# Latent cross-attention with rotary positions, then a tile-routed spline feed-forward layer

A Trainium2 kernel in raw Bass, and a series of changes to it. Each change is traced through the code, then its result is given.

The kernel runs `B` batches, the first and last written out separately and the middle ones in a `Fori` loop, and each batch walks groups of `HQ = 4` heads. The tensor engine forms scores, turned probabilities, attended values and output projections in the PSUM banks `psA` to `psD`, `psS` and `psT`; the scalar engine takes the high parts of the splits and the vector engine subtracts them for the low parts of queries, keys, values and attended values and adds projections into `acc`. SP loads activations and weights, partly through the two slots of `xs`, and stores results, while Pool prepares masks and, at the end, scatters the spline output with accumulating DMAs. The feed-forward steps of one batch are threaded through the heads of the next, and those of the last batch follow the loop. Every cross-engine order is a counted semaphore, with `Chain` counting a run of steps on one semaphore.

## The inputs

The reference program's inputs, by name, type and shape:

~~~text
x: float32 [8, 512, 1024]
ctx_2048: float32 [8, 512, 1024]
itok_BxS_0_1023: int32 [8, 512]
L0_xattn_W_kvc: float32 [1024, 256]
L0_xattn_W_dq: float32 [1024, 384]
L0_xattn_W_uq: float32 [384, 2048]
L0_xattn_W_qr: float32 [384, 1024]
L0_xattn_W_uk: float32 [256, 2048]
L0_xattn_W_kr: float32 [256, 64]
L0_xattn_W_uv: float32 [256, 2048]
L0_xattn_W_o: float32 [2048, 1024]
L0_ffn_ln_gamma: float32 [1024]
L0_ffn_ln_beta: float32 [1024]
L0_ffn_spline_bases: float32 [64, 16, 16]
L0_ffn_spline_slopes: float32 [64, 16, 16]
L0_ffn_output_scale: float32 [64]
~~~

## The kernel

This version passes the check below. Parts that the changes do not touch are left out, as marked.

~~~python
from contextlib import ExitStack
import concourse.bass as bass
from concourse import mybir
F32 = mybir.dt.float32
F32R = mybir.dt.float32r
BF16 = mybir.dt.bfloat16
I32 = mybir.dt.int32
U32 = mybir.dt.uint32
ALU = mybir.AluOpType
ACT = mybir.ActivationFunctionType
AX = mybir.AxisListType
P = 128
HALF = 512
LOOKBACK = 8
NEG = -1.0e30
BIG = 3.0e38
LN_EPS = 1e-5
ROUND = 8388608.0
GRID = 16
SLICE = 16
NT = 64
CLUSTERS = 8
def xattn_ffn_kernel(nc, x, ctx_in, seg, w_kvc, w_dq, w_uq, w_qr, w_uk, w_kr, w_uv, w_o,
                     gamma, beta, bases, slopes, oscale, cos_t, sin_t, out):
    B, T, D = x.shape
    KVC, QC = w_kvc.shape[1], w_dq.shape[1]
    R = w_kr.shape[1]
    HR = R // 2
    H = w_uq.shape[1] // P
    TT = T // P
    DB = D // P
    CB, QB = KVC // P, QC // P
    HQ = 4
    NQ = H // HQ
    SCALE = 1.0 / float(P + R) ** 0.5
    NTOK = B * T // P
# ... lines 37 to 39 left out
    CQ, DQ = 10, 14
    PAIRS = H // 2
    AN, BN, CN, DN = A0 + NQ * AQ, B0 + NQ * BQ, NQ * CQ, NQ * DQ
# ... lines 43 to 51 left out
    def pos_c(b, q, k):
        return b * CN + q * CQ + k
# ... lines 54 to 57 left out
    def pos_oc(b, q, pair, w):
        return pos_c(b, q, 2 + 4 * pair + w // 2)
    def pos_od(b, q, pair, w):
        return pos_d(b, q, 4 + 6 * pair + w // 2)
# ... lines 62 to 69 left out
    NF = 25
    NL = 5
    with ExitStack() as ctx:
        def sb(name, shape, dt=F32):
            return ctx.enter_context(nc.sbuf_tensor(name, shape, dt))
        def bank(name, dt=F32):
            return ctx.enter_context(nc.psum_tensor(name, [P, HALF], dt))
        def sem(name):
            return ctx.enter_context(nc.semaphore(name))
# ... lines 79 to 87 left out
        WO = [sb("w_o_pair_hi", [P, 2, D], F32R), sb("w_o_pair_lo", [P, 2, D], F32R)]
# ... lines 89 to 101 left out
        V = [sb("values_hi", [P, TT, HQ * P], F32R), sb("values_lo", [P, TT, HQ * P], F32R)]
        qh, ql = sb("q_hi", [P, T], F32R), sb("q_lo", [P, T], F32R)
        kh, kl = sb("k_hi", [P, T], F32R), sb("k_lo", [P, T], F32R)
        E = sb("exps_ring", [P, 2, T])
        Ph = [sb("probs_hi", [P, 2, T], F32R), sb("probs_lo", [P, 2, T], F32R)]
        PT = [sb("probsT_hi", [P, TT, T], F32R), sb("probsT_lo", [P, TT, T], F32R)]
# ... lines 108 to 207 left out
        oh_dram = nc.dram_tensor("onehot_scratch", [NTOK, P, NT], BF16).ap()
        ss_dram = nc.dram_tensor("slope_sign_scratch", [NT, SLICE], F32).ap()
# ... lines 210 to 230 left out
        def batches(eng, body):
            body(0, True, False)
            with eng.Fori(1, B - 1) as b:
                body(b, False, False)
            body(B - 1, False, True)
        block = ctx.enter_context(nc.Block())
        @block.sync
        def _(sp):
# ... lines 239 to 247 left out
            def load_xs(b, j):
                if j >= 2:
                    wait_apart(sp, fullT, b * TN + 2 * (j - 2) + 2)
                elif not (isinstance(b, int) and b == 0):
                    wait_apart(sp, s_wolo, 2 * PAIRS * b - 1 + j)
                src = x_t[b, j] if j < TT else c_t[b, j - TT]
                sp.dma_start(xs[:, j % 2, :], src).then_inc(s_xs[j % 2], 16)
# ... lines 255 to 283 left out
            def into(b, q, nxt):
                wait_apart(sp, s_sorted, b * NQ + q + 1)
                load_qr(nxt)
                for i in range(HQ - 1):
                    stack_head(b, q, i)
                wait_apart(sp, fullA, pos_a(b, q, 2))
                load_uq(q * HQ + 2, 0)
                wait_apart(sp, fullB, pos_b(b, q, 2))
                load_uk(q * HQ + 2, 0)
                if not (isinstance(b, int) and b == 0):
                    if not isinstance(q, int):
                        wait_apart(sp, s_f, ((b - 1) * TT + q) * NF)
                    wait_apart(sp, s_x1, 16 * TT * b)
                    sp.dma_start(fsel, o_t[b - 1, q] if isinstance(q, int) else
                                 o_t[b - 1, bass.ds(q, 1)].rearrange("a p d -> (a p) d")).then_inc(s_x1in, 16)
                stack_head(b, q, HQ - 1)
# ... lines 300 to 330 left out
            load_xs(0, 7)
            sp.dma_start(gb[:, :], gamma.rearrange("(a n) -> a n", a=1).broadcast_to([P, D])).then_inc(s_const, 16)
            sp.dma_start(bb[:, :], beta.rearrange("(a n) -> a n", a=1).broadcast_to([P, D])).then_inc(s_const, 16)
            for t in range(TT):
                sp.dma_start(acc[:, t, :], x_t[0, t]).then_inc(s_acc, 16)
            into(0, 0, 1)
            def ffn_stores(b, q):
                k = b * TT + q
                tile = bass.ds(q, 1)
                wait_apart(sp, s_fpool, k * 3 + 1)
                sp.dma_start(o_t[b, tile].rearrange("a p d -> (a p) d"), fy).then_inc(s_z, 16)
                wait_apart(sp, s_f, k * NF + 17)
                sp.dma_start(oh_dram[bass.ds(k, 1)].rearrange("a p t -> (a p) t"), oh[:, :]).then_inc(s_oh, 16)
            def body(b, first, last):
# ... lines 345 to 354 left out
                if not last:
# ... lines 356 to 358 left out
                    load_xs(b + 1, 6)
                    load_xs(b + 1, 7)
                    for t in range(TT):
                        ps_free, n = (freeC, pos_oc(b, NQ - 1, 1, TT + t)) if t % 2 == 0 else \
                                     (freeD, pos_od(b, NQ - 1, 1, TT + t))
                        wait_apart(sp, ps_free, n + 1)
                        sp.dma_start(o_t[b, t], acc[:, t, :]).then_inc(s_x1, 16)
                    into(b + 1, 0, 1)
                    wait_apart(sp, s_x1, 16 * TT * (b + 1))
                    for t in range(TT):
                        sp.dma_start(acc[:, t, :], x_t[b + 1, t]).then_inc(s_acc, 16)
            batches(sp, body)
            wait_apart(sp, fullA, B * AN)
            wait_apart(sp, fullB, B * BN)
            wait_apart(sp, fullC, B * CN)
            wait_apart(sp, fullD, B * DN)
            sp.dma_start(spl[:, 0, 0:256], bases.rearrange("t j g -> t (j g)")).then_inc(s_tab, 16)
            sp.dma_start(spl[:, 0, 256:512], slopes.rearrange("t j g -> t (j g)")).then_inc(s_tab, 16)
            sp.dma_start(tab[:, 2:3], oscale.rearrange("(t a) -> t a", a=1), allow_slow_non_contiguous=True)\
                .then_inc(s_tab, 16)
            for t in range(TT):
                ffn_stores(B - 1, t)
            wait_apart(sp, s_z, 16 * NTOK)
            wait_apart(sp, s_oh, 16 * NTOK)
            sp.dma_start(ohall, oh_dram.rearrange("k p t -> p k t")).then_inc(s_ohin, 16)
        @block.gpsimd
        def _(pool):
            n_set = [0]
            def setup(ins):
                n_set[0] += 1
                ins.then_inc(s_setup, 1)
                wait_apart(pool, s_setup, n_set[0])
            setup(pool.memset(idt, 0.0))
            setup(pool.affine_select(out=idt, in_=idt, compare_op=ALU.not_equal, fill=1.0,
# ... lines 393 to 403 left out
            pool.dma_start(sl[0:NT, :], slopes.rearrange("t j g -> t (j g)")).then_inc(s_sl, 16)
            wait_apart(pool, s_seta, 1)
            pool.dma_start(ss_dram, sgn64[0:NT, :]).then_inc(s_ssd, 16)
            wait_apart(pool, s_ssd, 16)
            pool.dma_start(ssf, ss_dram.rearrange("(a t) j -> a (t j)", a=1).broadcast_to([P, D]))\
                .then_inc(s_ssb, 16)
            wait_apart(pool, s_ssb, 16)
            setup(pool.tensor_copy(ssb[:, :], ssf))
            def masks(b, first):
                if not first:
                    wait_apart(pool, s_sm, b * H * TT)
                    for i in range(HQ):
                        wait_apart(pool, s_stack[i], 64 * b * NQ)
                pool.dma_start(segi[:, :], seg_v[b], allow_slow_non_contiguous=True).then_inc(s_seg, 16)
                wait_apart(pool, s_seg, 16 * (b + 1))
                c = Chain(pool, s_mask, b * NM)
# ... lines 420 to 498 left out
            for t in range(TT):
                ffn_norms(B - 1, t, acc[:, t, :])
                ffn_select(B - 1, t)
            wait_apart(pool, fullD, B * DN)
            wait_apart(pool, fullC, B * CN)
            wait_apart(pool, fullA, B * AN)
            wait_apart(pool, fullB, B * BN)
# ... lines 506 to 511 left out
            c.do(pool.tensor_copy(tab[:, 3:4], rampi[0:NT, 0:1]))
            rows = out.rearrange("b s (t j) -> (b s t) j", j=SLICE)
            wait_apart(pool, s_z, 16 * NTOK)
            for k in range(NTOK):
                if k % 8 == 0:
                    wait_apart(pool, s_gv, NG0 + (k // 8 + 1) * NGG)
                pool.indirect_dma_start(rows, bass.IndirectOffsetOnAxis(ap=idxi[:, k:k + 1], axis=0),
                                        fd[:, k, :], None, compute_op=ALU.add).then_inc(s_sc, 16)
            wait_apart(pool, s_sc, 16 * NTOK)
        @block.scalar
        def _(act):
            act.wait_ge(s_setv, 1)
            act.activation(sgn64[0:NT, :], ssum[0:NT, :], ACT.Sign).then_inc(s_seta, 1)
            def stage_turned(b, j, ctx_side):
                for half in range(2):
# ... lines 527 to 531 left out
                        act.wait_ge(s_z, 16 * (b - 1) * TT)
                    if k == 0 and isinstance(b, int) and b == 0:
                        act.wait_ge(s_setup, 11)
                        act.wait_ge(s_setup, 12)
                        act.wait_ge(s_ssd, 16)
                        act.wait_ge(s_setv, 7)
                    act.activation(xT[:, 4 * half:4 * half + 4, j * P:(j + 1) * P],
                                   psT[k % 2][:, :].rearrange("p (c n) -> p c n", c=4), ACT.Copy)\
                       .then_inc(freeT, 1)
            def down(ps, full, free, n, dst):
                act.wait_ge(full, n + 1)
                act.activation(dst, ps[:, :], ACT.Copy).then_inc(free, 1)
            def q_hi(b, q, i):
                act.wait_ge(fullA, pos_a(b, q, 1 + i) + 1)
                act.activation(qh[:, :], psA[:, :], ACT.Copy).then_inc(s_qhi, 1)
            def k_hi(b, q, i):
                act.wait_ge(fullB, pos_b(b, q, 1 + i) + 1)
                act.activation(kh[:, :], psB[:, :], ACT.Copy).then_inc(s_khi, 1)
            def values(b, q, kts=range(TT)):
                for kt in kts:
                    ps, full, free, n = ((psC, fullC, freeC, pos_c(b, q, kt // 2)) if kt % 2 == 0 else
                                         (psD, fullD, freeD, pos_d(b, q, kt // 2)))
                    act.wait_ge(full, n + 1)
                    act.activation(V[0][:, kt, :], ps[:, :], ACT.Copy).then_inc(s_vhi, 1)
# ... lines 556 to 558 left out
            def rope_hi(b, q, prev):
                act.wait_ge(s_rope, rope_base(b, q) + 4)
                if prev:
                    for i in range(HQ):
                        act.wait_ge(s_stack[i], 64 * (b * NQ + q))
                act.activation(rh[:, :, :], rr[:, :, :], ACT.Copy).then_inc(s_rhi, 1)
            def expo(b, q, i, qt):
                act.wait_ge(s_sm, tile_no(b, q, i, qt) + 1)
                act.activation(E[:, qt % 2, :], E[:, qt % 2, :], ACT.Exp, scale=-1.0,
                               bias=mx[:, i % 2, qt:qt + 1],
                               accum_out=rs[:, i % 2, qt:qt + 1]).then_inc(s_exp, 1)
            def probs_hi(b, q, i, qt, very_first):
                n = tile_no(b, q, i, qt)
                act.wait_ge(s_rinv, n + 1)
                if not very_first:
                    if qt < 2 and isinstance(q, int) and q == 0 and i == 0:
                        act.wait_ge(fullT, b * TN - 4 + 2 * qt + 2)
                    else:
                        act.wait_ge(fullT, pos_t(b, q, i, qt) - 2)
                act.activation(Ph[0][:, qt % 2, :], E[:, qt % 2, :], ACT.Copy,
                               scale=ri[:, i % 2, qt:qt + 1]).then_inc(s_prob, 1)
            def probs_turned(b, q, i, qt):
                for part in range(2):
                    act.wait_ge(fullT, pos_t(b, q, i, qt) + part + 1)
                    act.activation(PT[part][:, :, qt * P:(qt + 1) * P],
                                   psT[part][:, :].rearrange("p (c n) -> p c n", c=TT), ACT.Copy)\
                       .then_inc(freeT, 1)
            def attended(b, q, i):
                act.wait_ge(fullD, pos_av(b, q, i) + 1)
                act.activation(attn[0][:, i % 2, :], psD[:, :], ACT.Copy).then_inc(s_ahi, 1)
            def wo_hi(b, q, pair, j, very_first):
                n = (b * NQ + q) * 2 + pair
                act.wait_ge(s_wo[j], 16 * (n + 1))
                if not very_first:
                    act.wait_ge(fullC, pos_oc(b, q, 0, 8) if pair else pos_oc(b, q - 1, 1, 8))
                    act.wait_ge(fullD, pos_od(b, q, 0, 8) if pair else pos_od(b, q - 1, 1, 8))
                act.activation(WO[0][:, j, :], xs[:, j, :], ACT.Copy).then_inc(s_wohi, 1)
            def sign(b, t):
                act.wait_ge(s_f, (b * TT + t) * NF + 11)
                act.activation(fs, fx, ACT.Sign).then_inc(s_sign, 1)
            def prologue(b, first):
                for j in range(TT):
                    stage_turned(b, j, False)
                down(psA, fullA, freeA, b * AN, qc[:, 0, :])
                down(psB, fullB, freeB, b * BN, qc[:, 1, :])
                down(psA, fullA, freeA, b * AN + 1, qc[:, 2, :])
                stage_turned(b, 0, True)
                stage_turned(b, 1, True)
                stage_turned(b, 2, True)
                stage_turned(b, 3, True)
                rope_hi(b, 0, not first)
                down(psB, fullB, freeB, b * BN + 2, kvc[:, 0, :])
                down(psA, fullA, freeA, b * AN + 3, kvc[:, 1, :])
                k_rope_hi(b)
                q_hi(b, 0, 0)
                k_hi(b, 0, 0)
            prologue(0, True)
            def body(b, first, last):
                def head(q, i, q0, nxt=None):
                    vf = first and q0 and i == 0
                    if nxt is not None:
                        rope_hi(b, nxt, True)
                    expo(b, q, i, 0)
                    expo(b, q, i, 1)
                    probs_hi(b, q, i, 0, vf)
                    probs_hi(b, q, i, 1, vf)
                    if i > 0:
                        attended(b, q, i - 1)
                    elif not q0:
                        attended(b, q - 1, HQ - 1)
                    else:
                        values(b, 0, [1])
                    probs_turned(b, q, i, 0)
                    if i % 2 == 1:
                        wo_hi(b, q, i // 2, 0, first and q0 and i == 1)
                    expo(b, q, i, 2)
                    probs_hi(b, q, i, 2, False)
                    if q0 and i == 0:
                        values(b, 0, [2])
                    probs_turned(b, q, i, 1)
                    expo(b, q, i, 3)
                    if nxt is not None:
                        q_hi(b, nxt, 0)
                    elif i < HQ - 1:
                        q_hi(b, q, i + 1)
                    probs_hi(b, q, i, 3, False)
                    if q0 and i == 0:
                        values(b, 0, [3])
                    probs_turned(b, q, i, 2)
                    if nxt is not None:
                        k_hi(b, nxt, 0)
                    elif i < HQ - 1:
                        k_hi(b, q, i + 1)
                    probs_turned(b, q, i, 3)
                    if i % 2 == 1:
                        wo_hi(b, q, i // 2, 1, first and q0 and i == 1)
                    if i == 0 and not q0:
                        values(b, q)
                    if i == 0 and not first:
                        sign(b - 1, q)
# ... lines 659 to 670 left out
            for t in range(TT):
                sign(B - 1, t)
            act.wait_ge(s_z, 16 * NTOK)
            for g in range(NTOK // 4):
                act.wait_ge(s_g, 2 + g + 1)
# ... lines 676 to 678 left out
        def _(dve):
            dve.wait_ge(s_sl, 16)
            dve.tensor_reduce(ssum[0:NT, :], sl[0:NT, :].rearrange("p (j g) -> p j g", g=GRID), AX.X, ALU.add)\
               .then_inc(s_setv, 1)
            dve.wait_ge(s_wkr, 16)
            for c in range(2):
                dve.tensor_copy(wkra[:, :, c, :], wkr).then_inc(s_setv, 1)
                dve.tensor_scalar(wkrb[:, :, c, 0:HR], wkr[:, :, HR:R], -1.0, None, ALU.mult).then_inc(s_setv, 1)
                dve.tensor_copy(wkrb[:, :, c, HR:R], wkr[:, :, 0:HR]).then_inc(s_setv, 1)
            def norm_x(b, t):
                xt = xs[:, t % 2, :]
                dve.wait_ge(s_xs[t % 2], 16 * (b * TT + t // 2 + 1))
                c = Chain(dve, s_ln, (b * TT + t) * NL)
                for h in range(2):
                    c.do(dve.bn_stats(st[:, h, :], xt[:, h * HALF:(h + 1) * HALF]), wait=h == 1)
                c.do(dve.bn_aggr(mv[:, 0:2], st[:, :, :].rearrange("p a s -> p (a s)")))
                c.do(dve.tensor_scalar(mv[:, 2:3], mv[:, 1:2], LN_EPS, None, ALU.add), wait=False)
                dve.wait_ge(s_rstd, b * TT + t + 1)
                c.do(dve.tensor_scalar(xt, xt, mv[:, 0:1], mv[:, 3:4], ALU.subtract, ALU.mult))
                assert c.n == NL
            def rope_k(b):
                dve.wait_ge(s_rope, b * NR + 4)
                dve.wait_ge(s_rhi, b * (NQ + 1) + 1)
                dve.wait_ge(s_rlo, b * (NQ + 1) + 1)
                dve.wait_ge(fullA, b * AN + 5)
                dve.tensor_tensor(rt[:, 0, :], psA[:, :], cosT[:, :], ALU.mult).then_inc(freeA, 1)
                dve.wait_ge(fullB, b * BN + 4)
                dve.tensor_tensor(rt[:, 1, :], psB[:, :], sinT[:, :], ALU.mult).then_inc(freeB, 1)
                dve.wait_ge(freeA, b * AN + 5)
                dve.wait_ge(freeB, b * BN + 4)
                dve.tensor_tensor(rr[:, 0, :], rt[:, 0, :], rt[:, 1, :], ALU.add).then_inc(s_rope, 1)
            def rope_q(b, q):
                n = rope_no(b, q)
                c = Chain(dve, s_rope, rope_base(b, q))
                if not (isinstance(n, int) and n == 0):
                    dve.wait_ge(s_rope, rope_base(b, q))
                dve.wait_ge(fullA, pos_a(b, q, 0) + 1)
                c.do(dve.tensor_tensor(rt[:, 0, :], psA[:, :], cosT[:, :], ALU.mult), wait=False)
                dve.wait_ge(fullB, pos_b(b, q, 0) + 1)
                c.do(dve.tensor_tensor(rt[:, 1, :], psB[:, :], sinT[:, :], ALU.mult))
                if not (isinstance(n, int) and n == 0):
                    dve.wait_ge(s_rhi, n)
                    dve.wait_ge(s_rlo, n)
                c.do(dve.tensor_tensor(rr[:, 0, :], rt[:, 0, :], rt[:, 1, :], ALU.subtract))
                dve.tensor_tensor(rt[:, 0, :], psA[:, :], sinT[:, :], ALU.mult).then_inc(freeA, 1)
                dve.tensor_tensor(rt[:, 1, :], psB[:, :], cosT[:, :], ALU.mult).then_inc(freeB, 1)
                dve.wait_ge(freeA, pos_a(b, q, 0) + 1)
                dve.wait_ge(freeB, pos_b(b, q, 0) + 1)
                c.do(dve.tensor_tensor(rr[:, 1, :], rt[:, 0, :], rt[:, 1, :], ALU.add), wait=False)
            def q_lo(b, q, i):
                dve.wait_ge(s_qhi, b * H + q * HQ + i + 1)
                dve.tensor_tensor(ql[:, :], psA[:, :], qh[:, :].bitcast(F32), ALU.subtract)\
                   .then_inc(freeA, 1)
            def k_lo(b, q, i):
                dve.wait_ge(s_khi, b * H + q * HQ + i + 1)
                dve.tensor_tensor(kl[:, :], psB[:, :], kh[:, :].bitcast(F32), ALU.subtract)\
                   .then_inc(freeB, 1)
            def values_lo(b, q, kts=range(TT)):
                for kt in kts:
                    ps, free = (psC, freeC) if kt % 2 == 0 else (psD, freeD)
                    dve.wait_ge(s_vhi, (b * NQ + q) * TT + kt + 1)
                    dve.tensor_tensor(V[1][:, kt, :], ps[:, :], V[0][:, kt, :].bitcast(F32), ALU.subtract)\
                       .then_inc(free, 1)
            def mask_scores(b, q, i, qt, head0, very_first=False):
                n = tile_no(b, q, i, qt)
                if head0 and qt == 0:
                    dve.wait_ge(s_mask, (b + 1) * NM)
                if not very_first:
                    dve.wait_ge(s_plo, n - 1)
                wait_apart(dve, s_S, n + 1)
                dve.tensor_tensor_reduce(E[:, qt % 2, :], psS[qt % 2][:, :], mask[:, qt, :], -SCALE, BIG,
                                         ALU.add, ALU.min, mx[:, i % 2, qt:qt + 1]).then_inc(s_sm, 1)
            def invert(b, q, i, qt):
                dve.wait_ge(s_exp, tile_no(b, q, i, qt) + 1)
                dve.reciprocal(ri[:, i % 2, qt:qt + 1], rs[:, i % 2, qt:qt + 1]).then_inc(s_rinv, 1)
# ... lines 754 to 758 left out
            def attended_lo(b, q, i):
                dve.wait_ge(s_ahi, b * H + q * HQ + i + 1)
                dve.tensor_tensor(attn[1][:, i % 2, :], psD[:, :], attn[0][:, i % 2, :].bitcast(F32), ALU.subtract)\
                   .then_inc(freeD, 1)
            def add_out(b, q, pair, w, first_add=False):
                half, t = w // TT, w % TT
                if w % 2 == 0:
                    ps, full, free, n = psC, fullC, freeC, pos_oc(b, q, pair, w)
                else:
                    ps, full, free, n = psD, fullD, freeD, pos_od(b, q, pair, w)
                if first_add:
                    dve.wait_ge(s_acc, 16 * TT * (b + 1))
                dve.wait_ge(full, n + 1)
                a = acc[:, t, half * HALF:(half + 1) * HALF]
                dve.tensor_tensor(a, a, ps[:, :], ALU.add).then_inc(free, 1)
            def ffn_chunks(b, t, x1, tail):
                k = b * TT + t
                c = Chain(dve, s_f, k * NF)
                def stats_x():
                    if not tail:
                        wait_apart(dve, s_x1in, 16 * (k + 1))
                    elif t == 0:
                        dve.wait_ge(freeC, (b + 1) * CN)
                        dve.wait_ge(freeD, (b + 1) * DN)
                    for h in range(2):
                        c.do(dve.bn_stats(st2[:, h, :], x1[:, h * HALF:(h + 1) * HALF]), wait=h == 1)
                def aggregate_x():
                    c.do(dve.bn_aggr(mv2[:, 0:2], st2[:, :, :].rearrange("p a s -> p (a s)")))
                    c.do(dve.tensor_scalar(mv2[:, 2:3], mv2[:, 1:2], LN_EPS, None, ALU.add), wait=False)
                def norm():
                    dve.wait_ge(s_rstd2, 2 * k + 1)
# ... lines 790 to 792 left out
                def stats_norm():
                    for h in range(2):
                        c.do(dve.bn_stats(st2[:, h, :], fy[:, h * HALF:(h + 1) * HALF]), wait=h == 1)
                def aggregate_norm():
                    c.do(dve.bn_aggr(mv2[:, 4:6], st2[:, :, :].rearrange("p a s -> p (a s)")))
                    c.do(dve.tensor_scalar(mv2[:, 6:7], mv2[:, 5:6], LN_EPS, None, ALU.add), wait=False)
                def scale_in():
                    c.do(dve.scalar_tensor_tensor(out=fx, in0=fy, scalar=mv2[:, 4:5], in1=gb[:, :],
                                                  op0=ALU.subtract, op1=ALU.mult))
                def shift_in():
                    dve.wait_ge(s_rstd2, 2 * k + 2)
                    c.do(dve.scalar_tensor_tensor(out=fx, in0=fx, scalar=mv2[:, 7:8], in1=bb[:, :],
                                                  op0=ALU.mult, op1=ALU.add), wait=False)
                    assert c.n == 11
                def score_tiles():
                    dve.wait_ge(s_fpool, k * 3 + 2)
                    c.do(dve.tensor_reduce(ts[:, :], fs.rearrange("p (t j) -> p t j", j=SLICE), AX.X, ALU.add))
                def choose():
                    c.do(dve.tensor_reduce(cs[:, :], ts[:, :].rearrange("p (c t) -> p c t", c=CLUSTERS),
                                           AX.X, ALU.add))
                    wide = cs[:, :].rearrange("p (c a) -> p c a", a=1).broadcast_to([P, CLUSTERS, NT // CLUSTERS])
                    c.do(dve.scalar_tensor_tensor(out=key[:, :].rearrange("p (c t) -> p c t", c=CLUSTERS),
                                                  in0=wide, scalar=4096.0,
                                                  in1=tie[:, :].rearrange("p (c t) -> p c t", c=CLUSTERS),
                                                  op0=ALU.mult, op1=ALU.add))
                    c.do(dve.scalar_tensor_tensor(out=key[:, :], in0=ts[:, :], scalar=float(NT // CLUSTERS),
                                                  in1=key[:, :], op0=ALU.mult, op1=ALU.add))
                    c.do(dve.tensor_reduce(kmax[:, :], key[:, :], AX.X, ALU.max))
                    if not (isinstance(k, int) and k == 0):
                        dve.wait_ge(s_oh, z_before(k))
                    c.do(dve.tensor_scalar(oh[:, :], key[:, :], kmax[:, 0:1], None, ALU.is_equal), wait=False)
                    assert c.n == 17
                def take_slice():
                    xk = xsl[:, k, :]
                    wait_apart(dve, s_fpool, k * 3 + 3)
                    c.do(dve.tensor_reduce(xk, fsel.rearrange("p (t j) -> p j t", j=SLICE), AX.X, ALU.add))
                    c.do(dve.tensor_reduce(mm[:, 0:1], xk, AX.X, ALU.min), wait=False)
                    c.do(dve.tensor_reduce(mm[:, 1:2], xk, AX.X, ALU.max), wait=False)
                    c.do(dve.tensor_scalar(cand[:, 2, :], oh[:, :], 1.0, -BIG, ALU.subtract, ALU.mult))
                    c.do(dve.scalar_tensor_tensor(out=cand[:, 0, :], in0=oh[:, :], scalar=mm[:, 0:1],
                                                  in1=cand[:, 2, :], op0=ALU.mult, op1=ALU.add), wait=False)
                    c.do(dve.scalar_tensor_tensor(out=cand[:, 1, :], in0=oh[:, :], scalar=mm[:, 1:2],
                                                  in1=cand[:, 2, :], op0=ALU.mult, op1=ALU.subtract))
                    c.do(dve.tensor_tensor(run[:, 0, :], run[:, 0, :], cand[:, 0, :], ALU.min), wait=False)
                    c.do(dve.tensor_tensor(run[:, 1, :], run[:, 1, :], cand[:, 1, :], ALU.max))
                    assert c.n == NF
# ... lines 839 to 843 left out
            def prologue(b):
                rope_q(b, 0)
                rope_k(b)
                q_lo(b, 0, 0)
                k_lo(b, 0, 0)
            for t in range(TT):
                norm_x(0, t)
            dve.wait_ge(s_const, 64)
            dve.wait_ge(s_setup, 11)
            prologue(0)
            def body(b, first, last):
                def head(q, i, q0, nxt=None, ffn=None):
                    head0 = q0 and i == 0
                    vf = first and head0
                    adds = (q - 1, 1) if i == 0 and not q0 else (q, 0) if i == 2 else None
                    def piece(slot):
                        for part in (ffn[i][slot] if ffn else ()):
                            part()
                    def add(*ws):
                        for w in ws if adds else ():
                            add_out(b, adds[0], adds[1], w, q0 and w == 0)
                    if nxt is not None:
                        rope_q(b, nxt)
                    if i == HQ - 1:
                        add_out(b, q, 0, 6)
                        add_out(b, q, 0, 7)
                    mask_scores(b, q, i, 0, head0, vf)
                    mask_scores(b, q, i, 1, head0, vf)
                    invert(b, q, i, 0)
                    invert(b, q, i, 1)
# ... lines 874 to 923 left out
                        head(q, i, False, None, ffn)
                head(NQ - 1, HQ - 1, False)
                if not last:
                    norm_x(b + 1, 0)
                attended_lo(b, NQ - 1, HQ - 1)
                if not last:
                    norm_x(b + 1, 1)
                for t in range(TT):
                    add_out(b, NQ - 1, 1, 2 * t)
                    add_out(b, NQ - 1, 1, 2 * t + 1)
                    if t < 2 and not last:
                        norm_x(b + 1, t + 2)
                if not last:
                    prologue(b + 1)
            batches(dve, body)
            for t in range(TT):
                for step in ffn_chunks(B - 1, t, acc[:, t, :], True):
                    for slot in step:
                        for part in slot:
                            part()
            dve.wait_ge(s_g, 2)
            dve.wait_ge(s_tab, 48)
            c = Chain(dve, s_gv, 0)
            c.do(dve.tensor_reduce(tab[:, 0:1], psA[0:NT, 0:P], AX.X, ALU.min), wait=False)
            c.do(dve.tensor_reduce(tab[:, 1:2], psB[0:NT, 0:P], AX.X, ALU.max), wait=False)
            dve.wait_ge(s_g, 3 + NTOK // 4)
            def per_tile(v):
                return v.rearrange("p (k a) -> p k a", a=1).broadcast_to([P, NTOK, SLICE])
            c.do(dve.tensor_copy(fin, psC[:, 0:NTOK * 4].rearrange("p (k c) -> p k c", c=4)))
            c.do(dve.tensor_tensor(dena, fin[:, :, 1], fin[:, :, 0], ALU.subtract))
# ... lines 954 to 964 left out
            dve.wait_ge(s_iota, 6)
            c.do(dve.tensor_tensor(idxf, fin[:, :, 3], tokb, ALU.add))
            c.do(dve.tensor_copy(idxi, idxf))
            bs = bsel.rearrange("p m (k a j) -> p m k a j", a=2, j=SLICE)
            for m in range(4):
                rows = slice(m * 8, (m + 1) * 8)
                eq = eqb[:, (m % 2) * 2048:(m % 2 + 1) * 2048]
                cells = fg[:, rows, :].rearrange("p k (j a) -> p (k j) a", a=1)
                ramp = gramp.rearrange("p (a g) -> p a g", a=1).broadcast_to([P, 8 * SLICE, GRID])
                c.do(dve.tensor_tensor(eq.rearrange("p (k g) -> p k g", g=GRID),
                                       cells.broadcast_to([P, 8 * SLICE, GRID]), ramp, ALU.is_equal))
                for kk in range(8):
                    k = m * 8 + kk
                    ps = [psA, psB, psD, psS[0]][k % 4]
                    dve.wait_ge(s_gb, k + 1)
                    e = eq.rearrange("p (k j g) -> p k j g", j=SLICE, g=GRID)[:, kk, :, :]
                    pr = prod[:, k % 2, :].rearrange("p (a j g) -> p a j g", a=2, g=GRID)
                    for a in range(2):
                        ins = dve.tensor_tensor(pr[:, a], ps[:, a * 256:(a + 1) * 256]
                                                .rearrange("p (j g) -> p j g", g=GRID), e, ALU.mult)
                        if a == 0:
                            ins.then_inc(s_gv, 1)
                            c.n += 1
                        else:
                            ins.then_inc(s_gf, 1)
                    dve.wait_ge(s_gf, k + 1)
                    dve.wait_ge(s_gv, c.n)
                    c.do(dve.tensor_reduce(bsel[:, m, kk * 32:(kk + 1) * 32],
                                           prod[:, k % 2, :].rearrange("p (m g) -> p m g", g=GRID),
                                           AX.X, ALU.add), wait=False)
                dve.wait_ge(s_gv, c.n)
                c.do(dve.tensor_tensor(fd[:, rows], bs[:, m, :, 1, :], fl[:, rows], ALU.mult))
                c.do(dve.tensor_tensor(fd[:, rows], fd[:, rows], bs[:, m, :, 0, :], ALU.add))
                c.do(dve.tensor_tensor(fd[:, rows], fd[:, rows],
                                       fin[:, rows, 2].rearrange("p (k a) -> p k a", a=1)
                                       .broadcast_to([P, 8, SLICE]), ALU.mult), wait=False)
            assert c.n == NG, c.n
        @block.tensor
        def _(pe):
            def turn_stage(b, j, ctx_side):
# ... lines 1005 to 1007 left out
                else:
                    pe.wait_ge(s_ln, (b * TT + j + 1) * NL)
                for half in range(2):
                    k = 2 * jj + half
# ... lines 1012 to 1021 left out
            def down(ps, full, free, n, col):
                wait_free(free, n)
                for c in range(DB):
                    mm_ = pe.matmul(ps[:, :], wD[:, c, col * P:(col + 1) * P], xT[:, c, :],
                                    start=c == 0, stop=c == DB - 1)
                mm_.then_inc(full, 1)
# ... lines 1028 to 1056 left out
            def values(b, q, kts=range(TT)):
                pe.wait_ge(s_wuv, 16 * (b * NQ + q + 1))
                for kt in kts:
                    ps, full, free, n = ((psC, fullC, freeC, pos_c(b, q, kt // 2)) if kt % 2 == 0 else
                                         (psD, fullD, freeD, pos_d(b, q, kt // 2)))
                    wait_free(free, n)
                    for c in range(CB):
                        mm_ = pe.matmul(ps[:, :], kvc[:, c, kt * P:(kt + 1) * P], wuv[:, c, :],
                                        start=c == 0, stop=c == CB - 1)
                    mm_.then_inc(full, 1)
            def scores(b, q, i, qt, very_first):
# ... lines 1068 to 1083 left out
                if qt == 0:
                    pe.wait_ge(freeB, pos_b(b, q, 1 + i) + 1)
                pe.matmul(ps, qh[:, cols], kl[:, :], start=False, stop=True).then_inc(s_S, 1)
            def turn_probs(b, q, i, qt, part):
                pe.wait_ge(s_plo if part else s_prob, tile_no(b, q, i, qt) + 1)
                pe.wait_ge(freeT, pos_t(b, q, i, qt) + part - 1)
                for c in range(TT):
                    mm_ = pe.transpose(psT[part][:, c * P:(c + 1) * P].bitcast(F32R),
                                       Ph[part][:, qt % 2, c * P:(c + 1) * P], identr[:, :])
                mm_.then_inc(fullT, 1)
            def attend(b, q, i):
                pe.wait_ge(freeT, pos_t(b, q, i, TT - 1) + 2)
                if i == 0:
                    pe.wait_ge(freeC, pos_c(b, q, 2))
                pe.wait_ge(freeD, pos_av(b, q, i))
                for kt in range(TT):
                    for v, p in ((0, 0), (0, 1), (1, 0)):
                        mm_ = pe.matmul(psD[:, :], V[v][:, kt, i * P:(i + 1) * P], PT[p][:, kt, :],
                                        start=kt == 0 and v + p == 0, stop=kt == TT - 1 and v == 1)
                mm_.then_inc(fullD, 1)
            def out_proj(b, q, pair, w):
                half, t = w // TT, w % TT
                if w % 2 == 0:
                    ps, full, free, n = psC, fullC, freeC, pos_oc(b, q, pair, w)
                else:
                    ps, full, free, n = psD, fullD, freeD, pos_od(b, q, pair, w)
                if w == 0:
                    pe.wait_ge(s_wolo, 2 * ((b * NQ + q) * 2 + pair + 1))
                    pe.wait_ge(freeD, pos_od(b, q, pair, 0))
                pe.wait_ge(free, n)
                for i in range(2):
# ... lines 1115 to 1130 left out
            def into_heads(b):
# ... lines 1132 to 1135 left out
                keys(b, 0, 0)
            pe.wait_ge(s_setup, 4)
            for j in range(TT):
                turn_stage(0, j, False)
# ... lines 1140 to 1149 left out
                def head(q, i, q0, nxt=None):
                    vf = first and q0 and i == 0
                    outs = (q - 1, 1) if i == 0 and not q0 else (q, 0) if i == 2 else None
                    def project(*ws):
                        for w in ws if outs else ():
                            out_proj(b, outs[0], outs[1], w)
                    if nxt is not None:
                        rope_queries(b, nxt)
                    if i == HQ - 1:
                        out_proj(b, q, 0, 6)
                        out_proj(b, q, 0, 7)
                    scores(b, q, i, 0, vf)
                    scores(b, q, i, 1, vf)
                    if i > 0:
                        attend(b, q, i - 1)
                    elif not q0:
                        attend(b, q - 1, HQ - 1)
                    else:
                        values(b, 0, [1])
                    turn_probs(b, q, i, 0, 0)
                    scores(b, q, i, 2, vf)
                    turn_probs(b, q, i, 0, 1)
                    project(0, 1)
                    if q0 and i == 0:
                        values(b, 0, [2])
                    turn_probs(b, q, i, 1, 0)
                    scores(b, q, i, 3, vf)
                    turn_probs(b, q, i, 1, 1)
                    project(2, 3)
                    if q0 and i == 0:
                        values(b, 0, [3])
                    if nxt is not None:
                        queries(b, nxt, 0)
                    elif i < HQ - 1:
                        queries(b, q, i + 1)
                    turn_probs(b, q, i, 2, 0)
                    project(4)
                    turn_probs(b, q, i, 2, 1)
                    project(5)
                    if nxt is not None:
                        keys(b, nxt, 0)
                    elif i < HQ - 1:
                        keys(b, q, i + 1)
                    turn_probs(b, q, i, 3, 0)
                    if i == 0:
                        project(6)
                    turn_probs(b, q, i, 3, 1)
                    if i == 0:
                        project(7)
                    if i == 0 and not q0:
                        values(b, q)
# ... lines 1201 to 1227 left out
            batches(pe, body)
            pe.wait_ge(s_f, NTOK * NF)
            pe.wait_ge(freeA, B * AN)
            pe.wait_ge(freeB, B * BN)
# ... lines 1232 to 1234 left out
            for g in range(NTOK // 4):
# ... lines 1236 to 1239 left out
                mm_.then_inc(s_g, 1)
            pe.wait_ge(s_gv, 2)
            pe.wait_ge(s_iota, 6)
            pe.wait_ge(s_tab, 48)
            pe.wait_ge(s_ge, NTOK // 4)
            pe.wait_ge(freeC, B * CN)
            for k in range(NTOK):
                mm_ = pe.matmul(psC[:, k * 4:k * 4 + 4], ohT[:, k * P:(k + 1) * P], tab[:, :], start=True, stop=True)
            mm_.then_inc(s_g, 1)
            pe.wait_ge(freeD, B * DN)
            for k in range(NTOK):
                ps = [psA, psB, psD, psS[0]][k % 4]
                if k >= 4:
                    pe.wait_ge(s_gf, k - 3)
                pe.matmul(ps[:, :], ohT[:, k * P:(k + 1) * P], spl[:, 0, :],
                          start=True, stop=True).then_inc(s_gb, 1)
NM = 2 + 4 * 4
NR = 1 + 4 * 4
NG0, NGG = 2 + 15, 1 + 8 * 2 + 3
NG = NG0 + 4 * NGG
def wait_apart(eng, sem, n):
    eng.wait_ge(sem, n)
    if not isinstance(n, int):
        eng.sem_inc(AFTER[0], 1)
AFTER = []
class Chain:
    def __init__(self, eng, sem, base):
        self.eng, self.sem, self.base, self.n = eng, sem, base, 0
    def do(self, ins, wait=True):
        self.n += 1
        ins.then_inc(self.sem, 1)
        if wait:
            wait_apart(self.eng, self.sem, self.base + self.n)
_INS = ['x', 'ctx_2048', 'itok_BxS_0_1023', 'L0_xattn_W_kvc', 'L0_xattn_W_dq', 'L0_xattn_W_uq', 'L0_xattn_W_qr',
        'L0_xattn_W_uk', 'L0_xattn_W_kr', 'L0_xattn_W_uv', 'L0_xattn_W_o', 'L0_ffn_ln_gamma', 'L0_ffn_ln_beta',
        'L0_ffn_spline_bases', 'L0_ffn_spline_slopes', 'L0_ffn_output_scale']
_OUTS = [((8, 512, 1024), 'float32')]
def _rotary_tables(length, half):
# ... lines 1278 to 1282 left out
    return [_np.ascontiguousarray(_np.tile(f(ang).astype(_np.float32).T, (reps, 1))) for f in (_np.cos, _np.sin)]
def kernel(**inputs):
# ... lines 1285 to 1292 left out
    for name, a in data:
        arrays[f"in_{name}_dram"] = a
        args.append(nc.dram_tensor(f"in_{name}_dram", a.shape, _mybir.dt.from_np(a.dtype), kind="ExternalInput").ap())
    for i, (shape, dtype) in enumerate(_OUTS):
        dt = _mybir.dt.from_np(_np.dtype(dtype))
        args.append(nc.dram_tensor(f"out_{i}_dram", shape, dt, kind="ExternalOutput").ap())
# ... lines 1299 to 1303 left out
~~~

## The check

Each version is built for the chip and then run in the instruction-level simulator with its race detector on. The run must end, and the outputs must be finite and agree with the reference within bounds. A version can fail by a data race (a PSUM bank conflict among them), a semaphore race, a deadlock, NaN or inf, wrong values, a read of memory that it has not written, or a refusal by the build. The simulator fills memory that was never written with NaN and refuses most reads of bytes that still belong to an earlier tile.

## Change 1, to the kernel above

~~~diff
--- before.py
+++ after.py
@@ -359,9 +359,8 @@
                     load_xs(b + 1, 6)
                     load_xs(b + 1, 7)
                     for t in range(TT):
-                        ps_free, n = (freeC, pos_oc(b, NQ - 1, 1, TT + t)) if t % 2 == 0 else \
-                                     (freeD, pos_od(b, NQ - 1, 1, TT + t))
-                        wait_apart(sp, ps_free, n + 1)
+                        wait_apart(sp, freeC, pos_oc(b, NQ - 1, 1, 2 * t) + 1)
+                        wait_apart(sp, freeD, pos_od(b, NQ - 1, 1, 2 * t + 1) + 1)
                         sp.dma_start(o_t[b, t], acc[:, t, :]).then_inc(s_x1, 16)
                     into(b + 1, 0, 1)
                     wait_apart(sp, s_x1, 16 * TT * (b + 1))
@@ -618,6 +617,10 @@
                     vf = first and q0 and i == 0
                     if nxt is not None:
                         rope_hi(b, nxt, True)
+                    split_early = i == HQ - 1 and nxt is None
+                    if split_early:
+                        wo_hi(b, q, 1, 0, False)
+                        wo_hi(b, q, 1, 1, False)
                     expo(b, q, i, 0)
                     expo(b, q, i, 1)
                     probs_hi(b, q, i, 0, vf)
@@ -685,17 +688,20 @@
                 dve.tensor_copy(wkra[:, :, c, :], wkr).then_inc(s_setv, 1)
                 dve.tensor_scalar(wkrb[:, :, c, 0:HR], wkr[:, :, HR:R], -1.0, None, ALU.mult).then_inc(s_setv, 1)
                 dve.tensor_copy(wkrb[:, :, c, HR:R], wkr[:, :, 0:HR]).then_inc(s_setv, 1)
-            def norm_x(b, t):
+            def norm_stats(b, t):
                 xt = xs[:, t % 2, :]
                 dve.wait_ge(s_xs[t % 2], 16 * (b * TT + t // 2 + 1))
+                if not (isinstance(b, int) and b == 0 and t == 0):
+                    dve.wait_ge(s_ln, (b * TT + t) * NL)
                 c = Chain(dve, s_ln, (b * TT + t) * NL)
                 for h in range(2):
                     c.do(dve.bn_stats(st[:, h, :], xt[:, h * HALF:(h + 1) * HALF]), wait=h == 1)
                 c.do(dve.bn_aggr(mv[:, 0:2], st[:, :, :].rearrange("p a s -> p (a s)")))
                 c.do(dve.tensor_scalar(mv[:, 2:3], mv[:, 1:2], LN_EPS, None, ALU.add), wait=False)
+            def norm_x(b, t):
+                xt = xs[:, t % 2, :]
                 dve.wait_ge(s_rstd, b * TT + t + 1)
-                c.do(dve.tensor_scalar(xt, xt, mv[:, 0:1], mv[:, 3:4], ALU.subtract, ALU.mult))
-                assert c.n == NL
+                dve.tensor_scalar(xt, xt, mv[:, 0:1], mv[:, 3:4], ALU.subtract, ALU.mult).then_inc(s_ln, 1)
             def rope_k(b):
                 dve.wait_ge(s_rope, b * NR + 4)
                 dve.wait_ge(s_rhi, b * (NQ + 1) + 1)
@@ -761,7 +767,7 @@
                 dve.tensor_tensor(attn[1][:, i % 2, :], psD[:, :], attn[0][:, i % 2, :].bitcast(F32), ALU.subtract)\
                    .then_inc(freeD, 1)
             def add_out(b, q, pair, w, first_add=False):
-                half, t = w // TT, w % TT
+                half, t = w % 2, w // 2
                 if w % 2 == 0:
                     ps, full, free, n = psC, fullC, freeC, pos_oc(b, q, pair, w)
                 else:
@@ -777,9 +783,9 @@
                 def stats_x():
                     if not tail:
                         wait_apart(dve, s_x1in, 16 * (k + 1))
-                    elif t == 0:
-                        dve.wait_ge(freeC, (b + 1) * CN)
-                        dve.wait_ge(freeD, (b + 1) * DN)
+                    else:
+                        dve.wait_ge(freeC, pos_oc(b, NQ - 1, 1, 2 * t) + 1)
+                        dve.wait_ge(freeD, pos_od(b, NQ - 1, 1, 2 * t + 1) + 1)
                     for h in range(2):
                         c.do(dve.bn_stats(st2[:, h, :], x1[:, h * HALF:(h + 1) * HALF]), wait=h == 1)
                 def aggregate_x():
@@ -847,6 +853,7 @@
                 q_lo(b, 0, 0)
                 k_lo(b, 0, 0)
             for t in range(TT):
+                norm_stats(0, t)
                 norm_x(0, t)
             dve.wait_ge(s_const, 64)
             dve.wait_ge(s_setup, 11)
@@ -924,23 +931,27 @@
                         head(q, i, False, None, ffn)
                 head(NQ - 1, HQ - 1, False)
                 if not last:
+                    norm_stats(b + 1, 0)
                     norm_x(b + 1, 0)
+                    norm_stats(b + 1, 1)
                 attended_lo(b, NQ - 1, HQ - 1)
                 if not last:
                     norm_x(b + 1, 1)
                 for t in range(TT):
                     add_out(b, NQ - 1, 1, 2 * t)
+                    if t < 2 and not last:
+                        norm_stats(b + 1, t + 2)
                     add_out(b, NQ - 1, 1, 2 * t + 1)
                     if t < 2 and not last:
                         norm_x(b + 1, t + 2)
+                    if last:
+                        for step in ffn_chunks(b, t, acc[:, t, :], True):
+                            for slot in step:
+                                for part in slot:
+                                    part()
                 if not last:
                     prologue(b + 1)
             batches(dve, body)
-            for t in range(TT):
-                for step in ffn_chunks(B - 1, t, acc[:, t, :], True):
-                    for slot in step:
-                        for part in slot:
-                            part()
             dve.wait_ge(s_g, 2)
             dve.wait_ge(s_tab, 48)
             c = Chain(dve, s_gv, 0)
@@ -1102,7 +1113,7 @@
                                         start=kt == 0 and v + p == 0, stop=kt == TT - 1 and v == 1)
                 mm_.then_inc(fullD, 1)
             def out_proj(b, q, pair, w):
-                half, t = w // TT, w % TT
+                half, t = w % 2, w // 2
                 if w % 2 == 0:
                     ps, full, free, n = psC, fullC, freeC, pos_oc(b, q, pair, w)
                 else:
~~~

The change gives each add_out and out_proj pair one token tile, splits norm_x into norm_stats and norm_x, adds early wo_hi calls in the last head, and moves the tail ffn_chunks between the last add_out calls. Two things are to be checked: whether wo_hi splits each WO slot once per pair for s_wohi, and whether ffn_chunks' s_oh waits need no ffn_stores store held behind unfinished out_proj calls.

`split_early` holds where `i == HQ - 1 and nxt is None`, the last head of a batch, and there both `wo_hi(b, q, 1, 0, False)` and `wo_hi(b, q, 1, 1, False)` run ahead of `expo`. The two calls under `if i % 2 == 1` still stand and `i` is 3, so each slot is split twice and `s_wohi` gains four instead of two.

`NR = 1 + 4 * 4` counts one `rope_k` step and four groups of four `rope_q` steps, so with sixteen heads `PAIRS` is 8 and `load_xs(1, 0)` may refill slot 0 of `xs` at `s_wolo` 2*8-1 = 15, a count the first split of pair 7 already serves. The refill takes `s_xs[0]` from 64 to 80. The second `wo_hi` reads `xs[:, 0, :]` after waits on `s_wo[0]`, `fullC` and `fullD` only, so DMA and read are unordered.

In the last batch `ffn_stores(B - 1, t)` stands behind `fullC` at `B * CN`. That needs `out_proj` at w = 6, hence `add_out` at w = 4, now queued behind `ffn_chunks` for tile 1, whose rewrite of `oh` needs tile 0's store. That deadlock lies seven batches later; the race on `xs` ends batch 0.

Verdict: it fails with a data race.

Result: the version failed with a data race.

~~~text
RaceCondition: Single-core race (core 0)
READ(x_stage) without proper synchronization with prior op WRITE(x_stage) that updates x_in0 to 80, but this READ only waited on x_in0 >= 64. The prior op is SDMA packets on HWDGE queue of SP (qSPDynamicHW) engines 0,1,2,3,4,5,6,7,8,9,10,11,12,13,14,15 (#146 on engine 0).
Prior Instruction I-339 :  SP DMACopy wait:S[w_o_lo_done]>=15 out=[dt.float32@x_stage_set:[[2048, 128], [1, 1024]]] in=[dt.float32@in_x_dram_set+524288:[[1024, 128], [1, 1024]]] queue=qSPDynamicHW mode=Copy oob_is_err=True cce_op=AluOpType.bypass single_packet=False ant_dge_precooked=True  update:S[x_in0]+=16
[cut]
~~~

## Change 2, to the kernel above

~~~diff
--- before.py
+++ after.py
@@ -512,9 +512,8 @@
             c.do(pool.tensor_copy(tab[:, 3:4], rampi[0:NT, 0:1]))
             rows = out.rearrange("b s (t j) -> (b s t) j", j=SLICE)
             wait_apart(pool, s_z, 16 * NTOK)
+            wait_apart(pool, s_gv, NG)
             for k in range(NTOK):
-                if k % 8 == 0:
-                    wait_apart(pool, s_gv, NG0 + (k // 8 + 1) * NGG)
                 pool.indirect_dma_start(rows, bass.IndirectOffsetOnAxis(ap=idxi[:, k:k + 1], axis=0),
                                         fd[:, k, :], None, compute_op=ALU.add).then_inc(s_sc, 16)
             wait_apart(pool, s_sc, 16 * NTOK)
~~~

The change replaces the four per-group waits on s_gv in the final scatter loop with one wait for NG ahead of the loop. Two things are to be checked: whether the vector engine's increments bring s_gv to NG without needing anything the waiting Pool queue has yet to issue, and whether s_gv at NG implies that every row of fd and idxi is written.

`NG` is 17 + 4 * 20 = 97, and the replaced wait at k = 24 asked for `NG0 + 4 * NGG`, the same 97. Besides its own `s_gv`, the vector engine's printed closing waits name `s_g`, `s_tab`, `s_iota`, `s_gb` and `s_gf`. `s_gb` comes from tensor-engine matmuls, which from k = 4 wait on `s_gf`, raised by the vector engine's own products. Pool's `tab[:, 3:4]` copy stands above the wait. What the wait holds back is 32 scatters, which read `fd` and `idxi` and raise `s_sc`, awaited by Pool after its loop. The count therefore reaches 97 while Pool waits.

Each group adds one `is_equal`, eight counted products, eight reductions and three `fd` steps, which is 20, and `assert c.n == NG, c.n` fixes the total. A value of 97 thus needs every counted instruction, including the unwaited last multiply into `fd[:, rows]` and the `idxi` copy before the groups. The Trainium skill's page "PSUM — Partial Sum Buffer" states that an increment attached to an engine instruction fires on its completion, so all 32 rows are written before the first scatter.

Verdict: it passes the check.

Result: the version passed the check.

## Change 3, on top of change 2

~~~diff
--- before.py
+++ after.py
@@ -636,13 +636,13 @@
                         values(b, 0, [2])
                     probs_turned(b, q, i, 1)
                     expo(b, q, i, 3)
+                    probs_hi(b, q, i, 3, False)
+                    if q0 and i == 0:
+                        values(b, 0, [3])
                     if nxt is not None:
                         q_hi(b, nxt, 0)
                     elif i < HQ - 1:
                         q_hi(b, q, i + 1)
-                    probs_hi(b, q, i, 3, False)
-                    if q0 and i == 0:
-                        values(b, 0, [3])
                     probs_turned(b, q, i, 2)
                     if nxt is not None:
                         k_hi(b, nxt, 0)
@@ -760,7 +760,7 @@
                 dve.tensor_tensor(attn[1][:, i % 2, :], psD[:, :], attn[0][:, i % 2, :].bitcast(F32), ALU.subtract)\
                    .then_inc(freeD, 1)
             def add_out(b, q, pair, w, first_add=False):
-                half, t = w // TT, w % TT
+                half, t = w % 2, w // 2
                 if w % 2 == 0:
                     ps, full, free, n = psC, fullC, freeC, pos_oc(b, q, pair, w)
                 else:
@@ -776,9 +776,9 @@
                 def stats_x():
                     if not tail:
                         wait_apart(dve, s_x1in, 16 * (k + 1))
-                    elif t == 0:
-                        dve.wait_ge(freeC, (b + 1) * CN)
-                        dve.wait_ge(freeD, (b + 1) * DN)
+                    else:
+                        dve.wait_ge(freeC, pos_oc(b, NQ - 1, 1, 2 * t) + 1)
+                        dve.wait_ge(freeD, pos_od(b, NQ - 1, 1, 2 * t + 1) + 1)
                     for h in range(2):
                         c.do(dve.bn_stats(st2[:, h, :], x1[:, h * HALF:(h + 1) * HALF]), wait=h == 1)
                 def aggregate_x():
@@ -865,8 +865,9 @@
                         rope_q(b, nxt)
                     if i == HQ - 1:
                         add_out(b, q, 0, 6)
+                    mask_scores(b, q, i, 0, head0, vf)
+                    if i == HQ - 1:
                         add_out(b, q, 0, 7)
-                    mask_scores(b, q, i, 0, head0, vf)
                     mask_scores(b, q, i, 1, head0, vf)
                     invert(b, q, i, 0)
                     invert(b, q, i, 1)
@@ -946,6 +947,7 @@
             c.do(dve.tensor_reduce(tab[:, 0:1], psA[0:NT, 0:P], AX.X, ALU.min), wait=False)
             c.do(dve.tensor_reduce(tab[:, 1:2], psB[0:NT, 0:P], AX.X, ALU.max), wait=False)
             dve.wait_ge(s_g, 3 + NTOK // 4)
+            wide = [NTOK, SLICE]
             def per_tile(v):
                 return v.rearrange("p (k a) -> p k a", a=1).broadcast_to([P, NTOK, SLICE])
             c.do(dve.tensor_copy(fin, psC[:, 0:NTOK * 4].rearrange("p (k c) -> p k c", c=4)))
@@ -964,19 +966,17 @@
             dve.wait_ge(s_iota, 6)
             c.do(dve.tensor_tensor(idxf, fin[:, :, 3], tokb, ALU.add))
             c.do(dve.tensor_copy(idxi, idxf))
-            bs = bsel.rearrange("p m (k a j) -> p m k a j", a=2, j=SLICE)
-            for m in range(4):
-                rows = slice(m * 8, (m + 1) * 8)
-                eq = eqb[:, (m % 2) * 2048:(m % 2 + 1) * 2048]
-                cells = fg[:, rows, :].rearrange("p k (j a) -> p (k j) a", a=1)
-                ramp = gramp.rearrange("p (a g) -> p a g", a=1).broadcast_to([P, 8 * SLICE, GRID])
-                c.do(dve.tensor_tensor(eq.rearrange("p (k g) -> p k g", g=GRID),
-                                       cells.broadcast_to([P, 8 * SLICE, GRID]), ramp, ALU.is_equal))
-                for kk in range(8):
-                    k = m * 8 + kk
+            n0 = c.n
+            for g in range(2):
+                eq = eqb.rearrange("p (k g) -> p k g", g=GRID)
+                cells = fg[:, g * 16:(g + 1) * 16, :].rearrange("p k (j a) -> p (k j) a", a=1)
+                ramp = gramp.rearrange("p (a g) -> p a g", a=1).broadcast_to([P, 16 * SLICE, GRID])
+                c.do(dve.tensor_tensor(eq, cells.broadcast_to([P, 16 * SLICE, GRID]), ramp, ALU.is_equal))
+                for kk in range(16):
+                    k = g * 16 + kk
                     ps = [psA, psB, psD, psS[0]][k % 4]
                     dve.wait_ge(s_gb, k + 1)
-                    e = eq.rearrange("p (k j g) -> p k j g", j=SLICE, g=GRID)[:, kk, :, :]
+                    e = eqb.rearrange("p (k j g) -> p k j g", j=SLICE, g=GRID)[:, kk, :, :]
                     pr = prod[:, k % 2, :].rearrange("p (a j g) -> p a j g", a=2, g=GRID)
                     for a in range(2):
                         ins = dve.tensor_tensor(pr[:, a], ps[:, a * 256:(a + 1) * 256]
@@ -988,15 +988,16 @@
                             ins.then_inc(s_gf, 1)
                     dve.wait_ge(s_gf, k + 1)
                     dve.wait_ge(s_gv, c.n)
-                    c.do(dve.tensor_reduce(bsel[:, m, kk * 32:(kk + 1) * 32],
+                    c.do(dve.tensor_reduce(bsel[:, k // 8, (k % 8) * 32:(k % 8 + 1) * 32],
                                            prod[:, k % 2, :].rearrange("p (m g) -> p m g", g=GRID),
                                            AX.X, ALU.add), wait=False)
                 dve.wait_ge(s_gv, c.n)
-                c.do(dve.tensor_tensor(fd[:, rows], bs[:, m, :, 1, :], fl[:, rows], ALU.mult))
-                c.do(dve.tensor_tensor(fd[:, rows], fd[:, rows], bs[:, m, :, 0, :], ALU.add))
-                c.do(dve.tensor_tensor(fd[:, rows], fd[:, rows],
-                                       fin[:, rows, 2].rearrange("p (k a) -> p k a", a=1)
-                                       .broadcast_to([P, 8, SLICE]), ALU.mult), wait=False)
+            bs = bsel.rearrange("p m (k a j) -> p m k a j", a=2, j=SLICE)
+            fd4 = fd.rearrange("p (m k) j -> p m k j", m=4)
+            fl4 = fl.rearrange("p (m k) j -> p m k j", m=4)
+            c.do(dve.tensor_tensor(fd4, bs[:, :, :, 1, :], fl4, ALU.mult))
+            c.do(dve.tensor_tensor(fd4, fd4, bs[:, :, :, 0, :], ALU.add))
+            c.do(dve.tensor_tensor(fd, fd, per_tile(fin[:, :, 2]), ALU.mult), wait=False)
             assert c.n == NG, c.n
         @block.tensor
         def _(pe):
@@ -1254,8 +1255,7 @@
                           start=True, stop=True).then_inc(s_gb, 1)
 NM = 2 + 4 * 4
 NR = 1 + 4 * 4
-NG0, NGG = 2 + 15, 1 + 8 * 2 + 3
-NG = NG0 + 4 * NGG
+NG = 2 + 15 + 2 + 32 * 2 + 3
 def wait_apart(eng, sem, n):
     eng.wait_ge(sem, n)
     if not isinstance(n, int):
~~~

The change reorders q_hi, probs_hi, mask_scores and add_out, gives add_out a new mapping from w to half and token tile, and computes the closing spline selection in two groups of sixteen. Two things are to be checked: whether add_out and out_proj assign the same half and t to each w, and whether every read of eqb by the first group completes before the second group rewrites it.

`out_proj` keeps `half, t = w // TT, w % TT` with `TT = 4`, while `add_out` now has `half, t = w % 2, w // 2`. Over w = 0 to 7, `out_proj` produces (half, t) in the order (0,0), (0,1), (0,2), (0,3), (1,0), (1,1), (1,2), (1,3). `add_out` consumes them as (0,0), (1,0), (0,1), (1,1), (0,2), (1,2), (0,3), (1,3). Only w = 0 and w = 7 agree. At w = 4, for instance, the projection for half 1 of tile 0 is added into half 0 of tile 2 of `acc`. Both functions pick bank and position from `b`, `q`, `pair` and `w`, not from `half` or `t`, so every semaphore count still matches and the misplacement raises no race or stall.

`eqb` is read by two products per k. At kk = 15 of the first group, `dve.wait_ge(s_gf, k + 1)` asks for 16 and `dve.wait_ge(s_gv, c.n)` covers the other sixteen products. Both stand before the second `is_equal`, so that rewrite is ordered.

Six of eight projection blocks per head pair therefore land at the wrong tokens or columns, and the output carries wrong values.

Verdict: it gives wrong values.

Result: the version gave wrong values.

~~~text
output 0 (8, 512, 1024): relative error 7.862e-01 (under 2e-2 is asked for); farthest at (0, 380, 356): 39.47138977050781 for -7.837789535522461
~~~

## Change 4, on top of change 2

This one passes the check and is taken as given; later changes start from it.

~~~diff
--- before.py
+++ after.py
@@ -636,13 +636,13 @@
                         values(b, 0, [2])
                     probs_turned(b, q, i, 1)
                     expo(b, q, i, 3)
+                    probs_hi(b, q, i, 3, False)
+                    if q0 and i == 0:
+                        values(b, 0, [3])
                     if nxt is not None:
                         q_hi(b, nxt, 0)
                     elif i < HQ - 1:
                         q_hi(b, q, i + 1)
-                    probs_hi(b, q, i, 3, False)
-                    if q0 and i == 0:
-                        values(b, 0, [3])
                     probs_turned(b, q, i, 2)
                     if nxt is not None:
                         k_hi(b, nxt, 0)
@@ -807,12 +807,13 @@
                     dve.wait_ge(s_fpool, k * 3 + 2)
                     c.do(dve.tensor_reduce(ts[:, :], fs.rearrange("p (t j) -> p t j", j=SLICE), AX.X, ALU.add))
                 def choose():
-                    c.do(dve.tensor_reduce(cs[:, :], ts[:, :].rearrange("p (c t) -> p c t", c=CLUSTERS),
+                    by_cluster = {"c": CLUSTERS}
+                    c.do(dve.tensor_reduce(cs[:, :], ts[:, :].rearrange("p (c t) -> p c t", **by_cluster),
                                            AX.X, ALU.add))
                     wide = cs[:, :].rearrange("p (c a) -> p c a", a=1).broadcast_to([P, CLUSTERS, NT // CLUSTERS])
-                    c.do(dve.scalar_tensor_tensor(out=key[:, :].rearrange("p (c t) -> p c t", c=CLUSTERS),
+                    c.do(dve.scalar_tensor_tensor(out=key[:, :].rearrange("p (c t) -> p c t", **by_cluster),
                                                   in0=wide, scalar=4096.0,
-                                                  in1=tie[:, :].rearrange("p (c t) -> p c t", c=CLUSTERS),
+                                                  in1=tie[:, :].rearrange("p (c t) -> p c t", **by_cluster),
                                                   op0=ALU.mult, op1=ALU.add))
                     c.do(dve.scalar_tensor_tensor(out=key[:, :], in0=ts[:, :], scalar=float(NT // CLUSTERS),
                                                   in1=key[:, :], op0=ALU.mult, op1=ALU.add))
@@ -865,8 +866,9 @@
                         rope_q(b, nxt)
                     if i == HQ - 1:
                         add_out(b, q, 0, 6)
+                    mask_scores(b, q, i, 0, head0, vf)
+                    if i == HQ - 1:
                         add_out(b, q, 0, 7)
-                    mask_scores(b, q, i, 0, head0, vf)
                     mask_scores(b, q, i, 1, head0, vf)
                     invert(b, q, i, 0)
                     invert(b, q, i, 1)
@@ -946,6 +948,7 @@
             c.do(dve.tensor_reduce(tab[:, 0:1], psA[0:NT, 0:P], AX.X, ALU.min), wait=False)
             c.do(dve.tensor_reduce(tab[:, 1:2], psB[0:NT, 0:P], AX.X, ALU.max), wait=False)
             dve.wait_ge(s_g, 3 + NTOK // 4)
+            wide = [NTOK, SLICE]
             def per_tile(v):
                 return v.rearrange("p (k a) -> p k a", a=1).broadcast_to([P, NTOK, SLICE])
             c.do(dve.tensor_copy(fin, psC[:, 0:NTOK * 4].rearrange("p (k c) -> p k c", c=4)))
@@ -964,19 +967,17 @@
             dve.wait_ge(s_iota, 6)
             c.do(dve.tensor_tensor(idxf, fin[:, :, 3], tokb, ALU.add))
             c.do(dve.tensor_copy(idxi, idxf))
-            bs = bsel.rearrange("p m (k a j) -> p m k a j", a=2, j=SLICE)
-            for m in range(4):
-                rows = slice(m * 8, (m + 1) * 8)
-                eq = eqb[:, (m % 2) * 2048:(m % 2 + 1) * 2048]
-                cells = fg[:, rows, :].rearrange("p k (j a) -> p (k j) a", a=1)
-                ramp = gramp.rearrange("p (a g) -> p a g", a=1).broadcast_to([P, 8 * SLICE, GRID])
-                c.do(dve.tensor_tensor(eq.rearrange("p (k g) -> p k g", g=GRID),
-                                       cells.broadcast_to([P, 8 * SLICE, GRID]), ramp, ALU.is_equal))
-                for kk in range(8):
-                    k = m * 8 + kk
+            n0 = c.n
+            for g in range(2):
+                eq = eqb.rearrange("p (k g) -> p k g", g=GRID)
+                cells = fg[:, g * 16:(g + 1) * 16, :].rearrange("p k (j a) -> p (k j) a", a=1)
+                ramp = gramp.rearrange("p (a g) -> p a g", a=1).broadcast_to([P, 16 * SLICE, GRID])
+                c.do(dve.tensor_tensor(eq, cells.broadcast_to([P, 16 * SLICE, GRID]), ramp, ALU.is_equal))
+                for kk in range(16):
+                    k = g * 16 + kk
                     ps = [psA, psB, psD, psS[0]][k % 4]
                     dve.wait_ge(s_gb, k + 1)
-                    e = eq.rearrange("p (k j g) -> p k j g", j=SLICE, g=GRID)[:, kk, :, :]
+                    e = eqb.rearrange("p (k j g) -> p k j g", j=SLICE, g=GRID)[:, kk, :, :]
                     pr = prod[:, k % 2, :].rearrange("p (a j g) -> p a j g", a=2, g=GRID)
                     for a in range(2):
                         ins = dve.tensor_tensor(pr[:, a], ps[:, a * 256:(a + 1) * 256]
@@ -988,15 +989,16 @@
                             ins.then_inc(s_gf, 1)
                     dve.wait_ge(s_gf, k + 1)
                     dve.wait_ge(s_gv, c.n)
-                    c.do(dve.tensor_reduce(bsel[:, m, kk * 32:(kk + 1) * 32],
+                    c.do(dve.tensor_reduce(bsel[:, k // 8, (k % 8) * 32:(k % 8 + 1) * 32],
                                            prod[:, k % 2, :].rearrange("p (m g) -> p m g", g=GRID),
                                            AX.X, ALU.add), wait=False)
                 dve.wait_ge(s_gv, c.n)
-                c.do(dve.tensor_tensor(fd[:, rows], bs[:, m, :, 1, :], fl[:, rows], ALU.mult))
-                c.do(dve.tensor_tensor(fd[:, rows], fd[:, rows], bs[:, m, :, 0, :], ALU.add))
-                c.do(dve.tensor_tensor(fd[:, rows], fd[:, rows],
-                                       fin[:, rows, 2].rearrange("p (k a) -> p k a", a=1)
-                                       .broadcast_to([P, 8, SLICE]), ALU.mult), wait=False)
+            bs = bsel.rearrange("p m (k a j) -> p m k a j", a=2, j=SLICE)
+            fd4 = fd.rearrange("p (m k) j -> p m k j", m=4)
+            fl4 = fl.rearrange("p (m k) j -> p m k j", m=4)
+            c.do(dve.tensor_tensor(fd4, bs[:, :, :, 1, :], fl4, ALU.mult))
+            c.do(dve.tensor_tensor(fd4, fd4, bs[:, :, :, 0, :], ALU.add))
+            c.do(dve.tensor_tensor(fd, fd, per_tile(fin[:, :, 2]), ALU.mult), wait=False)
             assert c.n == NG, c.n
         @block.tensor
         def _(pe):
@@ -1254,8 +1256,7 @@
                           start=True, stop=True).then_inc(s_gb, 1)
 NM = 2 + 4 * 4
 NR = 1 + 4 * 4
-NG0, NGG = 2 + 15, 1 + 8 * 2 + 3
-NG = NG0 + 4 * NGG
+NG = 2 + 15 + 2 + 32 * 2 + 3
 def wait_apart(eng, sem, n):
     eng.wait_ge(sem, n)
     if not isinstance(n, int):
~~~

## Change 5, on top of change 4

~~~diff
--- before.py
+++ after.py
@@ -531,9 +531,6 @@
                         act.wait_ge(s_z, 16 * (b - 1) * TT)
                     if k == 0 and isinstance(b, int) and b == 0:
                         act.wait_ge(s_setup, 11)
-                        act.wait_ge(s_setup, 12)
-                        act.wait_ge(s_ssd, 16)
-                        act.wait_ge(s_setv, 7)
                     act.activation(xT[:, 4 * half:4 * half + 4, j * P:(j + 1) * P],
                                    psT[k % 2][:, :].rearrange("p (c n) -> p c n", c=4), ACT.Copy)\
                        .then_inc(freeT, 1)
@@ -598,6 +595,9 @@
             def prologue(b, first):
                 for j in range(TT):
                     stage_turned(b, j, False)
+                if first:
+                    act.wait_ge(s_setv, 1)
+                    act.activation(sgn64[0:NT, :], ssum[0:NT, :], ACT.Sign).then_inc(s_seta, 1)
                 down(psA, fullA, freeA, b * AN, qc[:, 0, :])
                 down(psB, fullB, freeB, b * BN, qc[:, 1, :])
                 down(psA, fullA, freeA, b * AN + 1, qc[:, 2, :])
@@ -617,6 +617,10 @@
                     vf = first and q0 and i == 0
                     if nxt is not None:
                         rope_hi(b, nxt, True)
+                    split_early = i == HQ - 1 and nxt is None
+                    if split_early:
+                        wo_hi(b, q, 1, 0, False)
+                        wo_hi(b, q, 1, 1, False)
                     expo(b, q, i, 0)
                     expo(b, q, i, 1)
                     probs_hi(b, q, i, 0, vf)
@@ -628,7 +632,7 @@
                     else:
                         values(b, 0, [1])
                     probs_turned(b, q, i, 0)
-                    if i % 2 == 1:
+                    if i % 2 == 1 and not split_early:
                         wo_hi(b, q, i // 2, 0, first and q0 and i == 1)
                     expo(b, q, i, 2)
                     probs_hi(b, q, i, 2, False)
~~~

The change adds a second Sign activation behind the first stage_turned calls, drops three waits before the first stage_turned write into xT, and adds early wo_hi calls in the last head. Two things are to be checked: whether xT shares no bytes with setup buffers such as ssum, sgn64 or ssf still in use at that write, and whether wo_hi runs once per pair and slot, as waiters on s_wohi count.

`s_ssd` reaches 16 when Pool's DMA has copied `sgn64` into `ss_dram`. The scalar engine takes no operand from that scratch, so its wait there orders one hazard, a rewrite of the bytes of `sgn64`. The write it guarded is the first `stage_turned` one into `xT`, so `sgn64` lies inside `xT`. The first Sign at the head of the scalar stream stays, and the added Sign writes those bytes again after four `stage_turned` calls, eight activations, have filled them.

Those eight raise `freeT`; the added Sign raises `s_seta`, whose wait `wait_apart(pool, s_seta, 1)` in Pool the first Sign already serves. The Trainium skill's page "Trainium Architecture — The Big Picture" says engines synchronize only through semaphores, so turned tiles counted on `freeT` do not order the matmuls of `down`, which read `xT[:, c, :]`, behind the added Sign. Its write into `xT` and that read race, and turned activations are overwritten besides.

`wo_hi` holds a second fault. The slot 0 call gained `and not split_early`, but the later slot 1 call kept `if i % 2 == 1`, so the last head splits slot 1 twice and raises `s_wohi` three times. That comes at the end of batch 0, after the first `down` has met the race.

Verdict: it fails with a data race.

Result: the version failed with a data race.

~~~text
RaceCondition: Single-core race (core 0)
READ(xT) without proper synchronization with prior op WRITE(xT) which is Activation instruction #10, but this READ is only synchronized with Activation instructions through #9.
Prior Instruction I-2118 : ACT Activation wait:S[setup_vector]>=1 out=[dt.float32@xT_set+512:[[4096, 64], [1, 16]]] in=[dt.float32@xT_set+528:[[4096, 64], [1, 16]], 0, 1, 0] func=ActivationFunctionType.Sign  update:S[setup_scalar]++1
Current Instruction I-7513 :  PE Matmult out=[dt.float32@psA_set:[[512, 128], [1, 512]]] in=[dt.float32@xT_set+512:[[4096, 128], [1, 512]], dt.float32@w_down_set+384:[[3072, 128], [1, 128]]] start_tensor_calc=False stop_tensor_calc=False tile_size=(128, 128) tile_position=(0, 0) 
~~~
